# A change to a kernel

A Trainium2 kernel in raw Bass for eight cores. Each change is traced through the code before it is run; then its result is given, and at the end why.

## The inputs

The reference program's inputs, by name, type and shape, before any split over the cores:

~~~text
L0_attn_x: float32 [4, 4096, 1024]
L0_attn_wq: float32 [1024, 1024]
L0_attn_wk: float32 [256, 1024]
L0_attn_wv: float32 [256, 1024]
L0_attn_wo: float32 [1024, 1024]
L0_attn_q_norm_w: float32 [64]
L0_attn_k_norm_w: float32 [64]
L0_ffn_W_r: float32 [1024, 1024]
L0_ffn_W_k: float32 [1024, 1024]
L0_ffn_W_v: float32 [1024, 1024]
L0_ffn_mu_r: float32 [1024]
L0_ffn_mu_k: float32 [1024]
~~~

## The kernel

This version passes the check below. Parts that the changes do not touch are left out, as marked.

~~~python
import numpy as np
import concourse.bass as bass
import concourse.mybir as mybir
from concourse.bass_utils import run_bass_kernel_spmd
F32 = mybir.dt.float32
AF = mybir.ActivationFunctionType
ALU = mybir.AluOpType
D = 1024
NCH = 8
NH = 16
HD = 64
B, L = 4, 4096
CORE_T = 2048
HALO = 16
TILE = 512
NT = CORE_T // TILE
TT = TILE + HALO
BLOCKS = [(0, 112), (112, 112), (224, 112), (336, 112), (448, 64)]
NB = len(BLOCKS)
NSTEP = 2 * NB
NU = 11
NLOAD = 22
NEG = -1e30
SHIFT = 8.0
# ... lines 25 to 47 left out
KQ, QM, QL, F0, F1, R0, R1, O0, O1, W0, W1 = range(NU)
XN, XK, XR, AT, KA = range(5)
PROD = [XN, XN, XN, XK, XK, XR, XR, AT, AT, KA, KA]
LOADS = [[0, 1], [2, 3], [4], [6, 7], [8, 9], [10, 11], [12, 13], [14, 15], [16, 17], [18, 19], [20, 21]]
VLOAD = 5
def build_program():
    nc = bass.Bass("TRN2", target_bir_lowering=False, dynamic_dma_scratch_size=1024)
    xin = nc.dram_tensor("xin", [128, NCH * (CORE_T + HALO)], F32, kind="ExternalInput").ap()
    yout = nc.dram_tensor("yout", [D, CORE_T], F32, kind="ExternalOutput").ap()
    w_all = nc.dram_tensor("w_all", [NLOAD * 128, 2048], F32, kind="ExternalInput").ap()
    c_mask = nc.dram_tensor("c_mask", [128, 1792], F32, kind="ExternalInput").ap()
    c_blk = nc.dram_tensor("c_blk", [128, 128], F32, kind="ExternalInput").ap()
    c_selq = nc.dram_tensor("c_selq", [128, 64], F32, kind="ExternalInput").ap()
    c_selqt = nc.dram_tensor("c_selqt", [128, 256], F32, kind="ExternalInput").ap()
    c_vec = nc.dram_tensor("c_vec", [128, 32], F32, kind="ExternalInput").ap()
    sb = lambda name, shape: nc.alloc_sbuf_tensor(name, shape, F32).ap()
    pm = lambda name, shape: nc.alloc_psum_tensor(name, shape, F32).ap()
    xn = sb("xn", [128, NCH * TT])
    xry = sb("xry", [128, NCH * TILE])
    xkr = sb("xkr", [128, NCH * TILE])
    kact = sb("kact", [128, NCH * TILE])
    qbuf = sb("qbuf", [128, NCH * TILE])
    tbufs = [sb("tbuf0", [128, 4096]), sb("tbuf1", [128, 4096])]
    wslots = [sb("wslot0", [128, 3584]), sb("wslot1", [128, 3584]),
              sb("wslot2", [128, 3584]), sb("wslot3", [128, 3584])]
    u2bufs = [sb("u2buf0", [128, 512]), sb("u2buf1", [128, 512])]
    p5bufs = [sb("p5buf0", [128, 512]), sb("p5buf1", [128, 512])]
    kbuf = sb("kbuf", [128, 2 * TT])
# ... lines 76 to 90 left out
    vec = sb("vec", [128, 32])
    onesd = sb("onesd", [128, 128])
    ones32 = sb("ones32", [128, 32])
    psS = pm("psS", [128, 1024])
    psN = pm("psN", [128, 512])
    psO = pm("psO", [128, 512])
    psD = [pm("psD0", [128, 512]), pm("psD1", [128, 512]), pm("psD2", [128, 512]), pm("psD3", [128, 512])]
    SCALE, EPS_LN, EPS_RMS, ZERO, FIRST = (vec[:, i:i + 1] for i in range(5))
    QNW, KNW = vec[:, 5:6], vec[:, 6:7]
    MUR = [vec[:, 8 + i:9 + i] for i in range(NCH)]
    MUK = [vec[:, 16 + i:17 + i] for i in range(NCH)]
    v3 = lambda ap, n: ap.rearrange("p (c t) -> p c t", t=n)
    ch = lambda buf, ci: buf[:, TILE * ci: TILE * ci + TILE]
    xnc = lambda ci, lo, n: xn[:, TT * ci + lo: TT * ci + lo + n]
    xn3, xry3, xkr3, kact3, qbuf3 = v3(xn, TT), v3(xry, TILE), v3(xkr, TILE), v3(kact, TILE), v3(qbuf, TILE)
    kbuf3, ct3, mask4 = v3(kbuf, TT), v3(pbuf, TILE), v3(mask, 448)
    RAW = {XN: xn3[:, :, HALO:TT], XK: xkr3, XR: xry3, AT: qbuf3, KA: kact3}
    def tparts(tt, prod):
        t4 = tbufs[(5 * tt + prod) % 2].rearrange("p (k c t) -> p k c t", k=4, c=4)
        t3 = t4[:, 2] if prod == XN else RAW[prod][:, 0:4, 256:512]
        return t4[:, 0], t4[:, 1], t3, t4[:, 3]
    sqparts = [kact, tbufs[1]]
    def quarter(j, row, col):
        tok = slice(256 * col, 256 * col + 256)
        if j == KQ:
            ktok = slice(HALO + 256 * col, HALO + 256 * col + 256)
            return [(0, 256, kbuf3[:, row:row + 1, ktok]), (256, 512, qbuf3[:, 4 * row:4 * row + 1, tok])]
        if j == QM:
            return [(0, 512, qbuf3[:, 4 * row + 1:4 * row + 3, tok])]
        if j == QL:
            return [(0, 256, qbuf3[:, 4 * row + 3:4 * row + 4, tok])]
        if j in (F0, F1):
            return [(0, 512, kact3[:, 4 * row + 2 * (j - F0):4 * row + 2 * (j - F0) + 2, tok])]
        if j in (R0, R1):
            return [(0, 512, xkr3[:, 4 * row + 2 * (j - R0):4 * row + 2 * (j - R0) + 2, tok])]
        return [(0, 512, ct3[:, 2 * row:2 * row + 2, tok])]
    width = lambda j: 256 * len(LOADS[j])
    sem = lambda name: nc.semaphore(name).__enter__()
    s_const, s_vec, s_init, s_x = sem("const"), sem("vec"), sem("init"), sem("x")
    s_x0 = [[sem("x0h%dc%d" % (h, i)) for i in range(4)] for h in range(2)]
    s_wa, s_sumx0, s_sumx1 = sem("wa"), sem("sumx0"), sem("sumx1")
    s_w = [sem("w0"), sem("w1"), sem("w2"), sem("w3")]
    s_s12, s_s34 = sem("s12"), sem("s34")
    s_free = [sem("free%d" % i) for i in range(4)]
    s_p1, s_p6, s_p2, s_p7, s_p4, s_p3 = (sem(n) for n in ("p1", "p6", "p2", "p7", "p4", "p3"))
    s_p1c, s_p5, s_p5c = sem("p1c"), sem("p5"), sem("p5c")
    s_u2, s_c22, s_c11, s_c21 = sem("u2"), sem("c22"), sem("c11"), sem("c21")
    s_t = sem("tparts")
    s_xsq, s_sums, s_stat = sem("xsq"), sem("sums"), sem("stat")
    s_msq, s_var, s_std, s_xn = sem("msq"), sem("var"), sem("std"), sem("xn")
    s_lnsq, s_lnadd = sem("lnsq"), sem("lnadd")
    s_ksq, s_kss, s_kstd, s_kn = sem("ksq"), sem("kss"), sem("kstd"), sem("kn")
    s_bhd, s_kh, s_khsq, s_khss, s_khstd = sem("bhd"), sem("kh"), sem("khsq"), sem("khss"), sem("khstd")
    s_qsq, s_qss, s_qstd, s_qrec = sem("qsq"), sem("qss"), sem("qstd"), sem("qrec")
    s_bc, s_bco, s_qn = sem("bc"), sem("bco"), sem("qn")
    s_vmm, s_v, s_halo, s_xk, s_xr = sem("vmm"), sem("v"), sem("halo"), sem("xk"), sem("xr")
    s_ncopy, s_den, s_rec = sem("ncopy"), sem("den"), sem("rec")
    s_s, s_mask, s_exp, s_pv, s_att = sem("s"), sem("mask"), sem("exp"), sem("pv"), sem("att")
    s_kact, s_r = sem("kact"), sem("r")
    s_xres, s_post, s_y, s_tail = sem("xres"), sem("post"), sem("y"), sem("tail")
    PARTS = [(0, HALO + 256), (HALO + 256, 256)]
    PART_PS = [(psS[:, 0:HALO + 256], psS[:, 512:768 + HALO]), (psN[:, 0:256], psO[:, 0:256])]
    order = []
    for tt in range(NT):
        for j in range(NU):
            order += [("G1", tt, j), ("G2", tt, j), ("G3", tt, j)]
            if j == QL:
                order += [("V", tt, g) for g in range(5)] + [("BC", tt, c) for c in (0, 2, 4, 6)]
    BANK = {job: (i % 4, i // 4) for i, job in enumerate(order)}
    def sync_program(e):
        def load_w(tt, pos):
            n = NLOAD * tt + pos
            dst = wslots[n % 4][:, 0:2048]
            e.dma_start(out=dst, in_=w_all[128 * pos:128 * pos + 128, :]).then_inc(s_w[n % 4], 16)
        def x_piece(lo, n):
            return xin[:, NCH * lo:NCH * lo + NCH * n].rearrange("p (c t) -> p c t", t=n)
        def x_tile(tt):
            return x_piece(HALO + TILE * tt, TILE)
        yout3 = yout.rearrange("(c p) t -> p c t", p=128)
        for h, (lo, n) in enumerate(PARTS):
            for i in range(4):
                e.dma_start(out=xn3[:, 2 * i:2 * i + 2, lo:lo + n],
                            in_=x_piece(lo, n)[:, 2 * i:2 * i + 2, :]).then_inc(s_x0[h][i], 16)
            if h == 0:
                e.dma_start(out=vec[:, :], in_=c_vec[:, :]).then_inc(s_vec, 16)
        for n in range(2):
            e.dma_start(out=wslots[n][:, 0:1024], in_=w_all[128 * n:128 * n + 128, 0:1024]).then_inc(s_wa, 16)
        for n in range(2):
            e.dma_start(out=wslots[n][:, 1024:2048], in_=w_all[128 * n:128 * n + 128, 1024:2048]).then_inc(s_w[n], 16)
        e.dma_start(out=blk[:, :], in_=c_blk[:, :]).then_inc(s_const, 16)
        e.dma_start(out=selq[:, :], in_=c_selq[:, :]).then_inc(s_const, 16)
        e.dma_start(out=selqt[:, :], in_=c_selqt[:, :]).then_inc(s_const, 16)
        load_w(0, 2)
        load_w(0, 3)
        e.dma_start(out=mask[:, :], in_=c_mask[:, :]).then_inc(s_const, 16)
        for tt in range(NT):
            u = NU * tt
            e.wait_ge(s_p3, u + KQ + 1)
            if tt == 0:
                e.wait_ge(s_kh, 1)
            load_w(tt, 4)
            load_w(tt, 5)
            e.wait_ge(s_p3, u + QM + 1)
            load_w(tt, 6)
# ... lines 195 to 202 left out
            if tt + 1 < NT:
                e.wait_ge(s_halo, tt + 1)
                e.dma_start(out=xn3[:, :, HALO:TT], in_=x_tile(tt + 1)).then_inc(s_x, 16)
            e.wait_ge(s_p3, u + F1 + 1)
            load_w(tt, 12)
# ... lines 208 to 214 left out
            if tt == 0:
                for (lo, n), skip in zip(PARTS, (HALO, 0)):
                    e.dma_start(out=xry3[:, :, lo + skip - HALO:lo + n - HALO],
                                in_=x_piece(lo, n)[:, :, skip:n]).then_inc(s_xres, 8 * 2)
            else:
                e.dma_start(out=xry3, in_=x_tile(tt)).then_inc(s_xres, 16)
# ... lines 221 to 247 left out
    def tensor_program(e):
        def bank(job):
            b, n = BANK[job]
            if n > 0:
                e.wait_ge(s_free[b], n)
            return psD[b]
        def product(tt, j, group, quad, rhs, first):
            ps = psD[BANK[group, tt, j][0]]
            for i, pos in enumerate(LOADS[j]):
                slot = wslots[(NLOAD * tt + pos) % 4]
                for c in range(4):
                    mm = e.matmul(ps[:, 256 * i:256 * i + 256],
                                  slot[:, 512 * quad + 128 * c:512 * quad + 128 * c + 128], rhs[:, c, :],
                                  start=(first and i == 0 and c == 0), stop=(c == 3), skip_group_check=True)
            return mm
        def front(tt, j):
            prod = PROD[j]
            bank(("G1", tt, j))
            if tt == 0 and j == KQ:
                e.wait_ge(s_wa, 32)
            else:
                for pos in LOADS[j]:
                    n = NLOAD * tt + pos
                    e.wait_ge(s_w[n % 4], 16 * (n // 4 + 1))
            if j == KQ:
                e.wait_ge(s_xn, 2 * tt + 1)
            elif j == F0:
                e.wait_ge(s_xk, tt + 1)
            elif j == R0:
                e.wait_ge(s_xr, tt + 1)
            elif j == O0:
                e.wait_ge(s_att, NB * tt + NB)
            elif j == W0:
                e.wait_ge(s_kact, 4 * tt + 4)
            product(tt, j, "G1", QA11, RAW[prod][:, 0:4, 0:256], True).then_inc(s_p1, 1)
        def weighed(tt, j):
            return (NLOAD - 1) * tt + LOADS[j][-1] + (1 if j <= QL else 0)
        def p5(tt, j):
            bank(("G3", tt, j))
            e.wait_ge(s_s12, weighed(tt, j))
            e.wait_ge(s_t, 4 * (5 * tt + PROD[j]) + 1)
            product(tt, j, "G3", QS1, tparts(tt, PROD[j])[0], True).then_inc(s_p5, 1)
        def p6(tt, j):
            e.wait_ge(s_p1c, NU * tt + j + 1)
            e.wait_ge(s_t, 4 * (5 * tt + PROD[j]) + 2)
            product(tt, j, "G2", QS2, tparts(tt, PROD[j])[1], False).then_inc(s_p6, 1)
        def p2(tt, j):
            if j == KQ:
                e.wait_ge(s_xn, 2 * tt + 2)
            e.wait_ge(s_p1c, NU * tt + j + 1)
            product(tt, j, "G1", QA12, RAW[PROD[j]][:, 4:8, 0:256], False).then_inc(s_p2, 1)
        def p7(tt, j):
            e.wait_ge(s_u2, NU * tt + j + 1)
            e.wait_ge(s_t, 4 * (5 * tt + PROD[j]) + 3)
            e.wait_ge(s_s34, weighed(tt, j))
            product(tt, j, "G2", QS3, tparts(tt, PROD[j])[2], False).then_inc(s_p7, 1)
        def p4(tt, j):
            e.wait_ge(s_c22, NU * tt + j + 1)
            e.wait_ge(s_t, 4 * (5 * tt + PROD[j]) + 4)
            product(tt, j, "G2", QA22, tparts(tt, PROD[j])[3], False).then_inc(s_p4, 1)
        def p4_last(tt, j):
            e.wait_ge(s_mask, NSTEP * tt + NSTEP)
            e.wait_ge(s_t, 4 * (5 * tt + PROD[j]) + 4)
            t4 = tparts(tt, PROD[j])[3]
            for i, pos in enumerate(LOADS[j]):
                slot = wslots[(NLOAD * tt + pos) % 4]
                for c in range(4):
                    mm = e.matmul(psS[:, 512 * i:512 * i + 256],
                                  slot[:, 512 * QA22 + 128 * c:512 * QA22 + 128 * c + 128], t4[:, c, :],
                                  start=(c == 0), stop=(c == 3))
                mm.then_inc(s_tail, 1)
        def p3(tt, j):
            e.wait_ge(s_p5c, NU * tt + j + 1)
            product(tt, j, "G3", QS4, RAW[PROD[j]][:, 4:8, 256:512], False).then_inc(s_p3, 1)
        def values_mm(tt, g):
            qoff, qlen = BLOCKS[g]
            ps = bank(("V", tt, g))
            n = NLOAD * tt + VLOAD
            wv = wslots[n % 4]
            if g == 0:
                e.wait_ge(s_w[n % 4], 16 * (n // 4 + 1))
            for ci in range(NCH):
                mm = e.matmul(ps[0:qlen + HALO, 0:256], xnc(ci, qoff, qlen + HALO),
                              wv[:, 256 * ci:256 * ci + 256], start=(ci == 0), stop=(ci == NCH - 1))
            mm.then_inc(s_vmm, 1)
        def scores(tt, st):
# ... lines 334 to 340 left out
            for par in range(2):
                q4 = qbuf3[64 * par:64 * par + 64, pair:8:2, qoff:qoff + qlen]
                mm = e.matmul(psS[0:kw, 512 * par:512 * par + 4 * qlen],
                              kbuf[64 * par:64 * par + 64, TT * pair + qoff:TT * pair + qoff + kw],
                              q4, start=True, stop=True)
            mm.then_inc(s_s, 1)
        def weigh(tt, st):
# ... lines 348 to 354 left out
            for par in range(2):
                p4 = pbuf[0:kw, 1024 * (st % 2) + 448 * par:1024 * (st % 2) + 448 * par + 4 * qlen]
                mm = e.matmul(psN[64 * par:64 * par + 64, 0:4 * qlen],
                              vbuf[0:kw, 256 * (st // 2) + 128 * pair + 64 * par:256 * (st // 2) + 128 * pair + 64 * par + 64],
                              p4, start=True, stop=True)
            mm.then_inc(s_pv, 1)
            if pair == 1:
                if tt + st > 1:
                    e.wait_ge(s_rec, NB * tt + st // 2)
                for par in range(2):
                    for k in range(2):
                        g = 32 * (2 * par + k)
                        mm = e.matmul(psO[g:g + 32, 0:4 * qlen], ones32[0:kw, :],
                                      pbuf[0:kw, 1024 * k + 448 * par:1024 * k + 448 * par + 4 * qlen],
                                      start=True, stop=True)
                mm.then_inc(s_den, 1)
        def attend(tt, st):
            if st + 1 < NSTEP:
                scores(tt, st + 1)
            weigh(tt, st)
        e.wait_ge(s_init, 1)
        for i in range(4):
            e.matmul(psD[BANK["G2", 0, KQ][0]][:, 128 * i:128 * i + 128], onesd[:, :], onesd[:, :],
                     start=(i == 0), stop=(i == 3), skip_group_check=True)
        for h, (lo, n) in enumerate(PARTS):
            for ci in range(NCH):
                e.wait_ge(s_xsq, NCH * h + ci + 1)
                e.matmul(PART_PS[h][1], onesd[:, :], sqparts[h][:, n * ci:n * ci + n],
                         start=(ci == 0), stop=(ci == NCH - 1))
            e.wait_ge((s_sumx0, s_sumx1)[h], 1)
            e.matmul(PART_PS[h][0], onesd[:, :], sumx[:, lo:lo + n], start=True, stop=True).then_inc(s_stat, 1)
        front(0, KQ)
        for tt in range(NT):
            if tt == 0:
                p2(tt, KQ)
                slot = wslots[0]
                e.wait_ge(s_bhd, 1)
                for i, (quad, rhs) in enumerate(((QA11, xn3[:, 0:4, 0:HALO]), (QA12, xn3[:, 4:8, 0:HALO]))):
                    for c in range(4):
                        e.matmul(psN[:, 0:HALO], slot[:, 512 * quad + 128 * c:512 * quad + 128 * c + 128],
                                 rhs[:, c, :], start=(i == 0 and c == 0), stop=(i == 1 and c == 3))
                e.wait_ge(s_s12, 1)
                for i, (quad, rhs) in enumerate(((QS1, xn3[:, 0:4, 0:HALO]), (QA22, v3(bhd, HALO)))):
                    for c in range(4):
                        mm = e.matmul(psO[:, 0:HALO], slot[:, 512 * quad + 128 * c:512 * quad + 128 * c + 128],
                                      rhs[:, c, :], start=(i == 0 and c == 0), stop=(i == 1 and c == 3))
                mm.then_inc(s_kh, 1)
            p5(tt, KQ)
            p6(tt, KQ)
            if tt > 0:
                p2(tt, KQ)
            p7(tt, KQ)
            front(tt, QM)
            p4(tt, KQ)
            p3(tt, KQ)
            if tt == 0:
                e.wait_ge(s_const, 64)
            p5(tt, QM)
            p6(tt, QM)
            for ko in range(2):
                e.wait_ge(s_ksq, tt + 1)
                e.matmul(psS[:, 512 * ko:512 * ko + 512], blk[:, :], ch(ksq, ko),
                         start=True, stop=True).then_inc(s_kss, 1)
            if tt == 0:
                e.wait_ge(s_khsq, 1)
                e.matmul(psN[:, 0:2 * HALO], blk[:, :], khs[:, :], start=True, stop=True).then_inc(s_khss, 1)
            p2(tt, QM)
            p7(tt, QM)
            front(tt, QL)
            p4(tt, QM)
            p3(tt, QM)
            p5(tt, QL)
            p6(tt, QL)
            p2(tt, QL)
            p7(tt, QL)
            values_mm(tt, 0)
            p4(tt, QL)
            p3(tt, QL)
            values_mm(tt, 1)
            e.wait_ge(s_qsq, 3 * tt + 3)
            if tt == 0:
                e.wait_ge(s_khstd, 1)
            for par in range(2):
                for i in range(4):
                    mm = e.matmul(psN[32 * i:32 * i + 32, :], selq[:, 32 * par:32 * par + 32],
                                  ch(kact, 2 * i + par), start=(par == 0), stop=(par == 1))
            mm.then_inc(s_qss, 1)
# ... lines 442 to 444 left out
            for i in range(4):
                ps = bank(("BC", tt, 2 * i))
                e.matmul(ps[:, :], selqt[32 * i:32 * i + 32, 0:128], qstd[32 * i:32 * i + 32, :],
                         start=True, stop=True).then_inc(s_bc, 1)
            e.wait_ge(s_kstd, tt + 1)
            for i in range(4):
                ps = [psS[:, 0:512], psS[:, 512:1024], psN[:, :], psO[:, :]][i]
                e.matmul(ps, selqt[32 * i:32 * i + 32, 128:256], qstd[32 * i:32 * i + 32, :],
                         start=True, stop=True).then_inc(s_bco, 1)
            front(tt, F0)
            p5(tt, F0)
            scores(tt, 0)
            p6(tt, F0)
            p2(tt, F0)
            attend(tt, 0)
            p7(tt, F0)
# ... lines 461 to 467 left out
            attend(tt, 3)
            p2(tt, F1)
            p7(tt, F1)
            attend(tt, 4)
# ... lines 472 to 498 left out
            if tt + 1 < NT:
                e.wait_ge(s_sums, tt + 1)
                e.matmul(psN[:, :], onesd[:, :], sumx[:, HALO:TT], start=True, stop=True)
                e.matmul(psO[:, :], onesd[:, :], sumsq[:, HALO:TT], start=True, stop=True).then_inc(s_stat, 1)
            p4(tt, O0)
            p3(tt, O0)
# ... lines 505 to 519 left out
    def vector_program(e):
        def bcast(row, n):
            return row.unsqueeze(1).broadcast_to([128, n, row.shape[1]])
        def c22(tt, j):
            n, b = NU * tt + j, BANK["G2", tt, j][0]
            if j > O0:
                e.drain()
            e.wait_ge(s_p7, n + 1)
            e.wait_ge(s_p5c, n + 1)
            for lo, hi, dst in quarter(j, 1, 1):
                op = e.tensor_tensor(dst, v3(psD[b][:, lo:hi], 256), v3(p5bufs[n % 2][:, lo:hi], 256), op=ALU.add)
            op.then_inc(s_c22, 1)
        def c12(tt, j):
            n, b = NU * tt + j, BANK["G3", tt, j][0]
            e.wait_ge(s_p3, n + 1)
            for lo, hi, dst in quarter(j, 0, 1):
                op = e.tensor_tensor(dst, v3(psD[b][:, lo:hi], 256), v3(u2bufs[n % 2][:, lo:hi], 256), op=ALU.add)
            op.then_inc(s_free[b], 1)
        def t12(tt, prod):
            raw, (t1, t2, _, _) = RAW[prod], tparts(tt, prod)
            e.tensor_tensor(t1, raw[:, 0:4, 256:512], raw[:, 0:4, 0:256], op=ALU.subtract).then_inc(s_t, 1)
            e.drain()
            e.tensor_tensor(t2, raw[:, 4:8, 256:512], t1, op=ALU.subtract).then_inc(s_t, 1)
        def t3(tt, prod):
            raw = RAW[prod]
            e.tensor_tensor(tparts(tt, prod)[2], raw[:, 4:8, 256:512], raw[:, 0:4, 256:512],
                            op=ALU.subtract).then_inc(s_t, 1)
        def t4(tt, prod):
            _, t2, _, t4_ = tparts(tt, prod)
            e.drain()
            e.tensor_tensor(t4_, RAW[prod][:, 4:8, 0:256], t2, op=ALU.subtract).then_inc(s_t, 1)
        def shift_diff(c):
            e.tensor_tensor(xry3[:, c:c + 2, :], xn3[:, c:c + 2, HALO:TT], xn3[:, c:c + 2, HALO - 1:TT - 1],
                            op=ALU.subtract)
        def mix(dst, mu, ci):
            return e.scalar_tensor_tensor(ch(dst, ci), ch(xry, ci), mu[ci], xnc(ci, HALO - 1, TILE),
                                          op0=ALU.mult, op1=ALU.add)
        def k_reciprocal(i):
            e.reciprocal(ksq[:, 256 * i:256 * i + 256], ksq[:, 256 * i:256 * i + 256])
        def v_copy(tt, g):
            b, n = BANK["V", tt, g]
            kw = BLOCKS[g][1] + HALO
            e.wait_ge(s_vmm, 5 * tt + g + 1)
            e.tensor_copy(vbuf[0:kw, 256 * g:256 * g + 256], psD[b][0:kw, 0:256]).then_inc(s_free[b], 1)
        def add_mask(tt, st):
# ... lines 565 to 571 left out
            for par in range(2):
                sc = v3(psS[0:kw, 512 * par:512 * par + 4 * qlen], qlen)
                mk = v3(mask[0:kw, 896 * pair + 448 * par:896 * pair + 448 * par + 448], 112)[:, :, 0:qlen]
                pb = v3(pbuf[0:kw, 1024 * (st % 2) + 448 * par:1024 * (st % 2) + 448 * par + 4 * qlen], qlen)
                op = e.scalar_tensor_tensor(pb, sc, SCALE[0:kw, :], mk, op0=ALU.mult, op1=ALU.add)
            op.then_inc(s_mask, 1)
        def denominators(tt, b):
            qlen = BLOCKS[b][1]
            e.drain()
            e.wait_ge(s_den, NB * tt + b + 1)
            e.reciprocal(rden[:, 0:4 * qlen], psO[:, 0:4 * qlen]).then_inc(s_rec, 1)
        def normalise(tt, b, k):
            qoff, qlen = BLOCKS[b]
            e.wait_ge(s_ncopy, NSTEP * tt + 2 * b + k + 1)
            e.drain()
            for row in range(0, 128, 32):
                g = 64 * (row // 64) + 32 * k
                q = qbuf3[row:row + 32, k:8:2, qoff:qoff + qlen]
                op = e.tensor_tensor(q, q, v3(rden[g:g + 32, 0:4 * qlen], qlen), op=ALU.mult)
            if k == 1:
                op.then_inc(s_att, 1)
        def post_o(tt, j):
            if j == O0:
                e.wait_ge(s_xres, 16 * (tt + 2))
            e.drain()
            for row in range(2):
                y = xry3[:, 4 * row + 2 * (j - O0):4 * row + 2 * (j - O0) + 2, :]
                e.tensor_tensor(y, y, ct3[:, 2 * row:2 * row + 2, :], op=ALU.add).then_inc(s_post, 1)
        def post_w(tt, j, row, lo, hi):
            e.wait_ge(s_r, 4 * tt + 4)
            e.wait_ge(s_c11 if row == 0 else s_c21, 4 * tt + 2 + j - W0 + 1)
            e.drain()
            st = slice(4 * row + 2 * (j - W0), 4 * row + 2 * (j - W0) + 2)
            c = ct3[:, 2 * row:2 * row + 2, lo:hi]
            e.tensor_tensor(c, c, xkr3[:, st, lo:hi], op=ALU.mult)
            e.drain()
            e.tensor_tensor(xry3[:, st, lo:hi], xry3[:, st, lo:hi], c, op=ALU.add).then_inc(s_post, 1)
        def sums_x(i):
            x3, s3 = xn3[:, :, HALO:TT], v3(ksq, TILE)
            if i == 0:
                e.tensor_tensor(s3, x3[:, 0:2, :], x3[:, 2:4, :], op=ALU.add)
            elif i < 3:
                e.drain()
                e.tensor_tensor(s3, s3, x3[:, 2 + 2 * i:4 + 2 * i, :], op=ALU.add)
            else:
                e.drain()
                e.tensor_tensor(sumx[:, HALO:TT], ch(ksq, 0), ch(ksq, 1), op=ALU.add)
        def ln_variance(n, ps, lo, hi):
            e.wait_ge(s_msq, n)
            e.scalar_tensor_tensor(lnb[:, lo:hi], ps, EPS_LN, lna[:, lo:hi],
                                   op0=ALU.add, op1=ALU.subtract).then_inc(s_var, 1)
        def ln_centre(c0, c1, ps, lo, hi):
            x = xn3[:, c0:c1, lo:hi]
            e.tensor_tensor(x, x, bcast(ps, c1 - c0), op=ALU.subtract)
        def ln_reciprocal(n, lo, hi):
            e.wait_ge(s_std, n)
            e.reciprocal(lnb[:, lo:hi], lna[:, lo:hi])
        def ln_scale(c0, c1, lo, hi):
            x = xn3[:, c0:c1, lo:hi]
            return e.tensor_tensor(x, x, bcast(lnb[:, lo:hi], c1 - c0), op=ALU.mult)
        e.memset(onesd[:, :], 1.0 / float(D))
        e.memset(ones32[:, :], 1.0).then_inc(s_init, 1)
        (l0, n0), (l1, n1) = PARTS
        acc = v3(ksq[:, 0:2 * n0], n0)
        e.wait_ge(s_x0[0][0], 16)
        e.wait_ge(s_x0[0][1], 16)
        e.tensor_tensor(acc, xn3[:, 0:2, 0:n0], xn3[:, 2:4, 0:n0], op=ALU.add)
        for i in range(2, 4):
            e.wait_ge(s_x0[0][i], 16)
            e.drain()
            e.tensor_tensor(acc, acc, xn3[:, 2 * i:2 * i + 2, 0:n0], op=ALU.add)
        e.drain()
        e.tensor_tensor(sumx[:, 0:n0], acc[:, 0], acc[:, 1], op=ALU.add).then_inc(s_sumx0, 1)
        e.wait_ge(s_vec, 16)
        ln_variance(1, PART_PS[0][1], 0, n0)
        ln_centre(0, 4, PART_PS[0][0], 0, n0)
        ln_reciprocal(1, 0, n0)
        e.drain()
        ln_scale(0, 4, 0, n0).then_inc(s_xn, 1)
        ln_variance(2, PART_PS[1][1], l1, TT)
        ln_centre(4, 8, PART_PS[0][0], 0, n0)
        e.drain()
        ln_scale(4, 8, 0, n0).then_inc(s_xn, 1)
        ln_centre(0, 8, PART_PS[1][0], l1, TT)
        e.drain()
        e.tensor_tensor(v3(bhd, HALO), xn3[:, 4:8, 0:HALO], xn3[:, 0:4, 0:HALO], op=ALU.subtract).then_inc(s_bhd, 1)
        ln_reciprocal(2, l1, TT)
        e.drain()
        ln_scale(0, 8, l1, TT)
        e.drain()
        t12(0, XN)
        t3(0, XN)
        t4(0, XN)
        for tt in range(NT):
            c22(tt, KQ)
            if tt > 0:
                e.wait_ge(s_y, 96 * tt)
            shift_diff(0)
            shift_diff(2)
            shift_diff(4)
            e.drain()
            mix(xkr, MUK, 0)
            c12(tt, KQ)
            shift_diff(6)
            mix(xkr, MUK, 1)
            e.drain()
            for ci in range(2, 6):
                mix(xkr, MUK, ci)
            c22(tt, QM)
            for ci in range(6, 8):
                op = mix(xkr, MUK, ci)
            op.then_inc(s_xk, 1)
            e.wait_ge(s_kstd, tt + 1)
            k_reciprocal(0)
            c12(tt, QM)
            for ci in range(4):
                mix(xry, MUR, ci)
            c22(tt, QL)
            for ci in range(4, 8):
                op = mix(xry, MUR, ci)
            op.then_inc(s_xr, 1)
            c12(tt, QL)
# ... lines 694 to 698 left out
            if tt == 0:
# ... lines 700 to 702 left out
                e.scalar_tensor_tensor(kbuf3[:, :, 0:HALO], kbuf3[:, :, 0:HALO], KNW,
                                       v3(khs, HALO), op0=ALU.mult, op1=ALU.mult)
            e.drain()
            e.scalar_tensor_tensor(kbuf3[:, :, HALO:TT], kbuf3[:, :, HALO:TT], KNW,
                                   v3(ksq, TILE), op0=ALU.mult, op1=ALU.mult).then_inc(s_kn, 1)
            v_copy(tt, 2)
            e.wait_ge(s_qstd, tt + 1)
            e.reciprocal(qstd[:, :], qstd[:, :]).then_inc(s_qrec, 1)
            v_copy(tt, 3)
            t12(tt, XK)
            v_copy(tt, 4)
            e.drain().then_inc(s_v, 1)
            e.tensor_copy(xn3[:, :, 0:HALO], xn3[:, :, TILE:TT]).then_inc(s_halo, 1)
            for i in range(4):
                b = BANK["BC", tt, 2 * i][0]
# ... lines 718 to 772 left out
            if tt + 1 < NT:
                e.wait_ge(s_lnsq, 2 * tt + 1)
                e.drain()
                e.tensor_tensor(ksq[:, :], pbuf[:, 0:1024], pbuf[:, 1024:2048], op=ALU.add).then_inc(s_lnadd, 1)
            c12(tt, R1)
            if tt + 1 < NT:
# ... lines 779 to 782 left out
            if tt + 1 < NT:
                e.drain()
                e.tensor_tensor(sumsq[:, HALO:TT], ch(ksq, 0), ch(ksq, 1), op=ALU.add).then_inc(s_sums, 1)
                t4(tt, AT)
            e.wait_ge(s_kact, 4 * tt + 4)
# ... lines 788 to 807 left out
            if tt + 1 < NT:
                e.drain()
                ln_scale(0, 4, HALO, TT).then_inc(s_xn, 1)
                ln_scale(4, 8, HALO, TT).then_inc(s_xn, 1)
            c22(tt, W0)
            for j in (W0, W1):
# ... lines 814 to 823 left out
        for i in range(2):
# ... lines 825 to 827 left out
            e.drain()
            e.tensor_tensor(xry3[:, st, 0:256], xry3[:, st, 0:256], ct3[:, 2 + i, 0:256], op=ALU.add).then_inc(s_post, 1)
    def scalar_program(e):
        def p1_copy(tt, j):
            w = width(j)
            b, n = BANK["G2", tt, j]
            e.wait_ge(s_p1, NU * tt + j + 1)
            if n > 0:
                e.wait_ge(s_free[b], n)
            e.copy(psD[b][:, 0:w], psD[BANK["G1", tt, j][0]][:, 0:w]).then_inc(s_p1c, 1)
        def p5_copy(tt, j):
            w, n = width(j), NU * tt + j
            e.wait_ge(s_p5, n + 1)
            if n > 1:
                e.wait_ge(s_c22, n - 1)
            e.copy(p5bufs[n % 2][:, 0:w], psD[BANK["G3", tt, j][0]][:, 0:w]).then_inc(s_p5c, 1)
        def u2(tt, j):
            w, n = width(j), NU * tt + j
            e.wait_ge(s_p6, n + 1)
            if n > 1:
                b, k = BANK["G3", (n - 2) // NU, (n - 2) % NU]
                e.wait_ge(s_free[b], k + 1)
            e.copy(u2bufs[n % 2][:, 0:w], psD[BANK["G2", tt, j][0]][:, 0:w]).then_inc(s_u2, 1)
        def evacuate(j):
            return AF.Relu if j in (F0, F1) else AF.Copy
        def c11(tt, j):
            b = BANK["G1", tt, j][0]
            e.wait_ge(s_p2, NU * tt + j + 1)
            if j == O0 and tt + 1 < NT:
                e.wait_ge(s_sums, tt + 1)
            if j > O0:
                e.wait_ge(s_post, 10 * tt + (2, 4, 7)[j - O1])
            for lo, hi, dst in quarter(j, 0, 0):
                op = e.activation(dst, v3(psD[b][:, lo:hi], 256), evacuate(j))
            op.then_inc(s_free[b], 1)
            if j >= O0:
                e.drain().then_inc(s_c11, 1)
        def c21(tt, j):
            b = BANK["G2", tt, j][0]
            if tt + 1 == NT and j == W1:
                e.wait_ge(s_c22, NU * tt + j + 1)
            else:
                e.wait_ge(s_p4, NU * tt + j + 1)
            for lo, hi, dst in quarter(j, 1, 0):
                op = e.activation(dst, v3(psD[b][:, lo:hi], 256), evacuate(j))
            op.then_inc(s_free[b], 1)
            if j >= O0:
                e.drain().then_inc(s_c21, 1)
        def finished(tt, j):
            b, n = BANK["G3", tt, j]
            e.wait_ge(s_free[b], n + 1)
            e.drain()
        def exps(tt, st):
            qlen = BLOCKS[st // 2][1]
            kw = qlen + HALO
            e.wait_ge(s_mask, NSTEP * tt + st + 1)
            pb = v3(pbuf[0:kw, 1024 * (st % 2):1024 * (st % 2) + 896], 448)[:, :, 0:4 * qlen]
            bias = FIRST if tt == 0 and st < 2 else ZERO
            e.activation(pb, pb, AF.Exp, bias=bias[0:kw, :]).then_inc(s_exp, 1)
        def take(tt, st):
            qoff, qlen = BLOCKS[st // 2]
            e.wait_ge(s_pv, NSTEP * tt + st + 1)
            e.copy(qbuf3[:, st % 2:8:2, qoff:qoff + qlen], v3(psN[:, 0:4 * qlen], qlen)).then_inc(s_ncopy, 1)
        def square_relu(tt, j, row):
            if row == 0:
                finished(tt, j)
            k = kact3[:, 4 * row + 2 * (j - F0):4 * row + 2 * (j - F0) + 2, :]
            e.activation(k[:, :, 256:512], k[:, :, 256:512], AF.Relu)
            e.drain()
            e.activation(k, k, AF.Square).then_inc(s_kact, 1)
        def sigmoid(tt, j):
            finished(tt, j)
            for row in range(2):
                r = xkr3[:, 4 * row + 2 * (j - R0):4 * row + 2 * (j - R0) + 2, :]
                e.activation(r, r, AF.Sigmoid).then_inc(s_r, 1)
        def ln_square(n, ps, lo, hi):
            e.wait_ge(s_stat, n)
            e.activation(lna[:, lo:hi], ps, AF.Square).then_inc(s_msq, 1)
        def ln_std(n, lo, hi):
            e.wait_ge(s_var, n)
            e.activation(lna[:, lo:hi], lnb[:, lo:hi], AF.Sqrt).then_inc(s_std, 1)
        e.wait_ge(s_init, 1)
        e.activation(qstd[:, 0:32], ones32[:, :], AF.Square)
        for h, (lo, n) in enumerate(PARTS):
            for ci in range(NCH):
                e.wait_ge(s_x0[h][ci // 2], 16)
                e.activation(sqparts[h][:, n * ci:n * ci + n], xnc(ci, lo, n), AF.Square).then_inc(s_xsq, 1)
                if h == 1 and ci == 2:
                    ln_square(1, PART_PS[0][0], 0, PARTS[0][1])
                elif h == 1 and ci == 4:
                    ln_std(1, 0, PARTS[0][1])
        ln_square(2, PART_PS[1][0], PARTS[1][0], TT)
        ln_std(2, PARTS[1][0], TT)
        e.wait_ge(s_vec, 16)
        p1_copy(0, KQ)
        for tt in range(NT):
            p5_copy(tt, KQ)
            u2(tt, KQ)
            c11(tt, KQ)
            p1_copy(tt, QM)
            c21(tt, KQ)
            finished(tt, KQ)
            e.activation(v3(ksq, TILE), kbuf3[:, :, HALO:TT], AF.Square).then_inc(s_ksq, 1)
            if tt == 0:
                e.wait_ge(s_kh, 1)
                for ko in range(2):
                    ps = (psN, psO)[ko]
                    e.copy(kbuf[:, TT * ko:TT * ko + HALO], ps[:, 0:HALO])
                    op = e.activation(khs[:, HALO * ko:HALO * ko + HALO], ps[:, 0:HALO], AF.Square)
                op.then_inc(s_khsq, 1)
            e.activation(kact3[:, 0:8:4, :], qbuf3[:, 0:8:4, :], AF.Square).then_inc(s_qsq, 1)
            p5_copy(tt, QM)
            u2(tt, QM)
            c11(tt, QM)
            e.wait_ge(s_kss, 2 * tt + 2)
            e.activation(ksq[:, :], psS[:, :], AF.Sqrt, bias=EPS_RMS).then_inc(s_kstd, 1)
            if tt == 0:
                e.wait_ge(s_khss, 1)
                e.activation(khs[:, :], psN[:, 0:2 * HALO], AF.Sqrt, bias=EPS_RMS).then_inc(s_khstd, 1)
            p1_copy(tt, QL)
            c21(tt, QM)
            finished(tt, QM)
            for row in range(2):
                st = slice(4 * row + 1, 4 * row + 3)
                op = e.activation(kact3[:, st, :], qbuf3[:, st, :], AF.Square)
            op.then_inc(s_qsq, 1)
            p5_copy(tt, QL)
            u2(tt, QL)
            c11(tt, QL)
            c21(tt, QL)
            finished(tt, QL)
            e.activation(kact3[:, 3:8:4, :], qbuf3[:, 3:8:4, :], AF.Square).then_inc(s_qsq, 1)
            e.wait_ge(s_qss, tt + 1)
            e.activation(qstd[:, :], psN[:, :], AF.Sqrt, bias=EPS_RMS).then_inc(s_qstd, 1)
            p1_copy(tt, F0)
            exps(tt, 0)
# ... lines 964 to 1002 left out
            if tt + 1 < NT:
# ... lines 1004 to 1006 left out
                e.wait_ge(s_den, NB * tt + NB)
                e.activation(v3(pbuf, TILE), xn3[:, 0:4, HALO:TT], AF.Square).then_inc(s_lnsq, 1)
            p5_copy(tt, R1)
            u2(tt, R1)
# ... lines 1011 to 1013 left out
            if tt + 1 < NT:
                e.wait_ge(s_lnadd, tt + 1)
                e.activation(v3(pbuf, TILE), xn3[:, 4:8, HALO:TT], AF.Square).then_inc(s_lnsq, 1)
            sigmoid(tt, R1)
            p5_copy(tt, O0)
# ... lines 1019 to 1022 left out
            if tt + 1 < NT:
                ln_square(tt + 3, psN[:, :], HALO, TT)
                ln_std(tt + 3, HALO, TT)
            p5_copy(tt, O1)
# ... lines 1027 to 1032 left out
            c11(tt, W0)
            p1_copy(tt, W1)
            c21(tt, W0)
            p5_copy(tt, W1)
            u2(tt, W1)
            c11(tt, W1)
            if tt + 1 < NT:
                p1_copy(tt + 1, KQ)
            c21(tt, W1)
    def gpsimd_program(e):
        def weight_sums(n, first, second):
            a11, a12, a22, a21, s1, s2, s4 = (wslots[n % 4][:, 512 * i:512 * i + 512] for i in range(7))
            if first:
                e.tensor_tensor(s1, a21, a22, op=ALU.add)
                e.drain()
                e.tensor_tensor(s2, s1, a11, op=ALU.subtract).then_inc(s_s12, 1)
            if second:
                e.tensor_tensor(a21, a11, a21, op=ALU.subtract)
                e.drain()
                e.tensor_tensor(s4, a12, s2, op=ALU.subtract).then_inc(s_s34, 1)
        lo, n = PARTS[1]
        acc = v3(u2bufs[0], n)
        e.wait_ge(s_x0[1][0], 16)
        e.wait_ge(s_x0[1][1], 16)
        e.tensor_tensor(acc, xn3[:, 0:2, lo:lo + n], xn3[:, 2:4, lo:lo + n], op=ALU.add)
        for i in range(2, 4):
            e.wait_ge(s_x0[1][i], 16)
            e.drain()
            e.tensor_tensor(acc, acc, xn3[:, 2 * i:2 * i + 2, lo:lo + n], op=ALU.add)
        e.drain()
        e.tensor_tensor(sumx[:, lo:lo + n], acc[:, 0], acc[:, 1], op=ALU.add).then_inc(s_sumx1, 1)
        e.wait_ge(s_wa, 32)
        for n in range(2):
            e.wait_ge(s_w[n], 16)
            weight_sums(n, True, False)
        for n in range(2):
            weight_sums(n, False, True)
        for tt in range(NT):
            for pos in range(2 if tt == 0 else 0, NLOAD):
                if pos == VLOAD:
                    continue
                n = NLOAD * tt + pos
                if n == 2:
                    e.wait_ge(s_t, 2)
                e.wait_ge(s_w[n % 4], 16 * (n // 4 + 1))
                weight_sums(n, True, True)
    with nc.Block() as block:
        block.sync(sync_program)
        block.tensor(tensor_program)
        block.vector(vector_program)
# ... lines 1083 to 1085 left out
_NC_CACHE = [None]
def kernel(L0_attn_x, L0_attn_wq, L0_attn_wk, L0_attn_wv, L0_attn_wo,
# ... lines 1088 to 1090 left out
    def units(w, half):
        w = np.asarray(w, dtype=np.float32)
        out = []
        for u in range(half // 128):
            quads = [w[r * half + 128 * u:r * half + 128 * u + 128, 512 * c:512 * c + 512]
                     for r, c in ((0, 0), (0, 1), (1, 1), (1, 0))]
            q = np.stack([a.T.reshape(4, 128, 128) for a in quads])
            out.append(q.transpose(2, 0, 1, 3).reshape(128, 2048))
        return out
    wv = np.asarray(L0_attn_wv, dtype=np.float32).T.reshape(NCH, 128, 256).transpose(1, 0, 2).reshape(128, 2048)
    w_all = np.ascontiguousarray(np.concatenate(
        units(L0_attn_wk, 128) + units(L0_attn_wq, 512) + [wv] + units(L0_ffn_W_k, 512)
# ... lines 1103 to 1105 left out
    for c in range(8):
# ... lines 1107 to 1111 left out
        else:
            xcore = xt[:, CORE_T - HALO: 2 * CORE_T]
        x3 = xcore.reshape(NCH, 128, CORE_T + HALO).transpose(1, 0, 2)
        cuts = [0, HALO + 256] + [HALO + TILE * t for t in range(1, NT + 1)]
        xcore = np.concatenate([x3[:, :, a:b].reshape(128, -1) for a, b in zip(cuts[:-1], cuts[1:])], axis=1)
# ... lines 1117 to 1120 left out
        vec[:, 5] = np.tile(np.asarray(L0_attn_q_norm_w, dtype=np.float32), 2)
        vec[:, 6] = np.tile(np.asarray(L0_attn_k_norm_w, dtype=np.float32), 2)
# ... lines 1123 to 1139 left out
~~~

## The check

Each version is built for the chip and then run in the instruction-level simulator with its race detector on. The run must end, and the outputs must be finite and agree with the reference within bounds. A version can fail by a data race, a semaphore race, a deadlock, NaN or inf, wrong values, a read of memory that it has not written, or a refusal by the build. The simulator fills memory that was never written with NaN and refuses most reads of bytes that still belong to an earlier tile. The race detector takes semaphore waits and drains, with what follows from them, as order. Queue order serves between TensorE's matmuls and transposes, except in the row-tile case below; on another engine it does not order a compute instruction's write after an earlier compute instruction's read, whatever the distance. It also counts as data races, when nothing orders them, two engines on one PSUM bank and 32-partition quadrant, reads included; two matmuls from different row tiles of one tiling mode into one bank and quadrant; and two Pool instructions in which different Q7 cores both read or both write the same 16 partitions, the cores being counted from each operand's start partition. A wait on an engine's compute instruction covers its earlier compute instructions. Most reads of SBUF or PSUM bytes last written under another tensor's name are refused, padding included.

## Change 1, to the kernel above

~~~diff
--- before.py
+++ after.py
@@ -109,6 +109,7 @@
         t4 = tbufs[(5 * tt + prod) % 2].rearrange("p (k c t) -> p k c t", k=4, c=4)
         t3 = t4[:, 2] if prod == XN else RAW[prod][:, 0:4, 256:512]
         return t4[:, 0], t4[:, 1], t3, t4[:, 3]
+    XSTAGE = [xry, xkr]
     sqparts = [kact, tbufs[1]]
     def quarter(j, row, col):
         tok = slice(256 * col, 256 * col + 256)
@@ -127,7 +128,7 @@
     width = lambda j: 256 * len(LOADS[j])
     sem = lambda name: nc.semaphore(name).__enter__()
     s_const, s_vec, s_init, s_x = sem("const"), sem("vec"), sem("init"), sem("x")
-    s_x0 = [[sem("x0h%dc%d" % (h, i)) for i in range(4)] for h in range(2)]
+    s_x0 = [[sem("x0h%dc%d" % (h, i)) for i in range(2)] for h in range(2)]
     s_wa, s_sumx0, s_sumx1 = sem("wa"), sem("sumx0"), sem("sumx1")
     s_w = [sem("w0"), sem("w1"), sem("w2"), sem("w3")]
     s_s12, s_s34 = sem("s12"), sem("s34")
@@ -168,9 +169,9 @@
             return x_piece(HALO + TILE * tt, TILE)
         yout3 = yout.rearrange("(c p) t -> p c t", p=128)
         for h, (lo, n) in enumerate(PARTS):
-            for i in range(4):
-                e.dma_start(out=xn3[:, 2 * i:2 * i + 2, lo:lo + n],
-                            in_=x_piece(lo, n)[:, 2 * i:2 * i + 2, :]).then_inc(s_x0[h][i], 16)
+            for i in range(2):
+                e.dma_start(out=XSTAGE[h][:, 4 * n * i:4 * n * i + 4 * n],
+                            in_=xin[:, NCH * lo + 4 * n * i:NCH * lo + 4 * n * i + 4 * n]).then_inc(s_x0[h][i], 16)
             if h == 0:
                 e.dma_start(out=vec[:, :], in_=c_vec[:, :]).then_inc(s_vec, 16)
         for n in range(2):
@@ -386,13 +387,14 @@
         front(0, KQ)
         for tt in range(NT):
             if tt == 0:
-                p2(tt, KQ)
                 slot = wslots[0]
-                e.wait_ge(s_bhd, 1)
+                e.wait_ge(s_xn, 2)
                 for i, (quad, rhs) in enumerate(((QA11, xn3[:, 0:4, 0:HALO]), (QA12, xn3[:, 4:8, 0:HALO]))):
                     for c in range(4):
-                        e.matmul(psN[:, 0:HALO], slot[:, 512 * quad + 128 * c:512 * quad + 128 * c + 128],
+                        e.matmul(psS[:, 0:HALO], slot[:, 512 * quad + 128 * c:512 * quad + 128 * c + 128],
                                  rhs[:, c, :], start=(i == 0 and c == 0), stop=(i == 1 and c == 3))
+                p2(tt, KQ)
+                e.wait_ge(s_bhd, 1)
                 e.wait_ge(s_s12, 1)
                 for i, (quad, rhs) in enumerate(((QS1, xn3[:, 0:4, 0:HALO]), (QA22, v3(bhd, HALO)))):
                     for c in range(4):
@@ -411,12 +413,13 @@
                 e.wait_ge(s_const, 64)
             p5(tt, QM)
             p6(tt, QM)
+            if tt == 0:
+                e.wait_ge(s_khsq, 1)
             for ko in range(2):
                 e.wait_ge(s_ksq, tt + 1)
                 e.matmul(psS[:, 512 * ko:512 * ko + 512], blk[:, :], ch(ksq, ko),
                          start=True, stop=True).then_inc(s_kss, 1)
             if tt == 0:
-                e.wait_ge(s_khsq, 1)
                 e.matmul(psN[:, 0:2 * HALO], blk[:, :], khs[:, :], start=True, stop=True).then_inc(s_khss, 1)
             p2(tt, QM)
             p7(tt, QM)
@@ -632,34 +635,44 @@
         e.memset(onesd[:, :], 1.0 / float(D))
         e.memset(ones32[:, :], 1.0).then_inc(s_init, 1)
         (l0, n0), (l1, n1) = PARTS
+        x0, x1 = (v3(XSTAGE[h][:, 0:NCH * n], n) for h, (_, n) in enumerate(PARTS))
         acc = v3(ksq[:, 0:2 * n0], n0)
         e.wait_ge(s_x0[0][0], 16)
-        e.wait_ge(s_x0[0][1], 16)
-        e.tensor_tensor(acc, xn3[:, 0:2, 0:n0], xn3[:, 2:4, 0:n0], op=ALU.add)
+        e.tensor_tensor(acc, x0[:, 0:2, :], x0[:, 2:4, :], op=ALU.add)
         for i in range(2, 4):
-            e.wait_ge(s_x0[0][i], 16)
-            e.drain()
-            e.tensor_tensor(acc, acc, xn3[:, 2 * i:2 * i + 2, 0:n0], op=ALU.add)
+            e.wait_ge(s_x0[0][1], 16)
+            e.drain()
+            e.tensor_tensor(acc, acc, x0[:, 2 * i:2 * i + 2, :], op=ALU.add)
         e.drain()
         e.tensor_tensor(sumx[:, 0:n0], acc[:, 0], acc[:, 1], op=ALU.add).then_inc(s_sumx0, 1)
         e.wait_ge(s_vec, 16)
+        def centre_first(h, c0, c1):
+            lo, n = PARTS[h]
+            e.tensor_tensor(xn3[:, c0:c1, lo:lo + n], (x0, x1)[h][:, c0:c1, :], bcast(PART_PS[h][0], c1 - c0),
+                            op=ALU.subtract)
         ln_variance(1, PART_PS[0][1], 0, n0)
-        ln_centre(0, 4, PART_PS[0][0], 0, n0)
+        centre_first(0, 0, 4)
         ln_reciprocal(1, 0, n0)
         e.drain()
         ln_scale(0, 4, 0, n0).then_inc(s_xn, 1)
-        ln_variance(2, PART_PS[1][1], l1, TT)
-        ln_centre(4, 8, PART_PS[0][0], 0, n0)
+        centre_first(0, 4, 8)
         e.drain()
         ln_scale(4, 8, 0, n0).then_inc(s_xn, 1)
-        ln_centre(0, 8, PART_PS[1][0], l1, TT)
+        ln_variance(2, PART_PS[1][1], l1, TT)
+        centre_first(1, 0, 4)
         e.drain()
         e.tensor_tensor(v3(bhd, HALO), xn3[:, 4:8, 0:HALO], xn3[:, 0:4, 0:HALO], op=ALU.subtract).then_inc(s_bhd, 1)
         ln_reciprocal(2, l1, TT)
         e.drain()
-        ln_scale(0, 8, l1, TT)
+        ln_scale(0, 4, l1, TT)
         e.drain()
-        t12(0, XN)
+        raw, (t1, t2, _, _) = RAW[XN], tparts(0, XN)
+        e.tensor_tensor(t1, raw[:, 0:4, 256:512], raw[:, 0:4, 0:256], op=ALU.subtract).then_inc(s_t, 1)
+        centre_first(1, 4, 8)
+        e.drain()
+        ln_scale(4, 8, l1, TT)
+        e.drain()
+        e.tensor_tensor(t2, raw[:, 4:8, 256:512], t1, op=ALU.subtract).then_inc(s_t, 1)
         t3(0, XN)
         t4(0, XN)
         for tt in range(NT):
@@ -910,8 +923,8 @@
         e.activation(qstd[:, 0:32], ones32[:, :], AF.Square)
         for h, (lo, n) in enumerate(PARTS):
             for ci in range(NCH):
-                e.wait_ge(s_x0[h][ci // 2], 16)
-                e.activation(sqparts[h][:, n * ci:n * ci + n], xnc(ci, lo, n), AF.Square).then_inc(s_xsq, 1)
+                e.wait_ge(s_x0[h][ci // 4], 16)
+                e.activation(sqparts[h][:, n * ci:n * ci + n], XSTAGE[h][:, n * ci:n * ci + n], AF.Square).then_inc(s_xsq, 1)
                 if h == 1 and ci == 2:
                     ln_square(1, PART_PS[0][0], 0, PARTS[0][1])
                 elif h == 1 and ci == 4:
@@ -931,7 +944,7 @@
             if tt == 0:
                 e.wait_ge(s_kh, 1)
                 for ko in range(2):
-                    ps = (psN, psO)[ko]
+                    ps = (psS, psO)[ko]
                     e.copy(kbuf[:, TT * ko:TT * ko + HALO], ps[:, 0:HALO])
                     op = e.activation(khs[:, HALO * ko:HALO * ko + HALO], ps[:, 0:HALO], AF.Square)
                 op.then_inc(s_khsq, 1)
@@ -1051,14 +1064,13 @@
                 e.drain()
                 e.tensor_tensor(s4, a12, s2, op=ALU.subtract).then_inc(s_s34, 1)
         lo, n = PARTS[1]
-        acc = v3(u2bufs[0], n)
+        acc, x1 = v3(u2bufs[0], n), v3(XSTAGE[1][:, 0:NCH * n], n)
         e.wait_ge(s_x0[1][0], 16)
-        e.wait_ge(s_x0[1][1], 16)
-        e.tensor_tensor(acc, xn3[:, 0:2, lo:lo + n], xn3[:, 2:4, lo:lo + n], op=ALU.add)
+        e.tensor_tensor(acc, x1[:, 0:2, :], x1[:, 2:4, :], op=ALU.add)
         for i in range(2, 4):
-            e.wait_ge(s_x0[1][i], 16)
-            e.drain()
-            e.tensor_tensor(acc, acc, xn3[:, 2 * i:2 * i + 2, lo:lo + n], op=ALU.add)
+            e.wait_ge(s_x0[1][1], 16)
+            e.drain()
+            e.tensor_tensor(acc, acc, x1[:, 2 * i:2 * i + 2, :], op=ALU.add)
         e.drain()
         e.tensor_tensor(sumx[:, lo:lo + n], acc[:, 0], acc[:, 1], op=ALU.add).then_inc(s_sumx1, 1)
         e.wait_ge(s_wa, 32)
~~~

### Trace

1. Hunks in the diff's order.
 - `XSTAGE = [xry, xkr]` names two existing buffers.
 - `s_x0` becomes two semaphores per half.
 - Sync: two DMAs per half into `XSTAGE[h]`, not four into `xn3`.
 - Tensor, tt=0: the QA11/QA12 halo group moves before `p2`, into `psS[:, 0:16]`, after `s_xn` 2; `s_bhd` is waited after `p2`.
 - Tensor, QM: `s_khsq` is waited before the `blk` matmuls.
 - Vector prologue: sums from `x0`, `centre_first`, `ln_variance(2)` later, second half centred and scaled in two groups, `t12(0, XN)` inlined.
 - Scalar: squares read `XSTAGE`; the halo copy reads `psS`.
 - Gpsimd: sums read `x1`.

2. DMA shapes. Half 0 has lo=0, n=272: destinations are columns 0:1088 and 1088:2176 of `xry` (4096 wide), sources the same columns of `xin`. Half 1 has lo=272, n=256: destinations 0:1024 and 1024:2048 of `xkr`, sources 2176:3200 and 3200:4224. `x_piece` gives the layout "p (c t)" with t=n, so each DMA carries four whole chunks. `cuts` starts `[0, HALO + 256, HALO + 512]`, which agrees. In bounds and correctly laid out.

3. Staged reads before landing? Scalar chunk ci waits `s_x0[h][ci // 4]`, and chunks 0..3 are DMA 0. Vector's first add reads chunks 0:4 after `s_x0[0][0]`; i=2,3 read 4:6 and 6:8 after `s_x0[0][1]`. Gpsimd does the same with `s_x0[1]`. `centre_first(1, ...)` reads `xkr` with no direct DMA wait on Vector, but `ln_variance(2)` waits `s_msq` 2, from Scalar's `ln_square(2)`, issued after all eight half-1 squares and their waits. Landing is covered. Only `xry[:, 0:2176]` and `xkr[:, 0:2048]` are read, all written.

4. Is `xn` fully written? Half 0 centres chunks 0:4 and 4:8 over columns 0:272, half 1 both groups over 272:528. The 16 halo columns are in half 0.
 Each centre is followed by a drain before its scale. For (0,0,4), `ln_reciprocal(1)` is between and the drain follows it. For (1,0,4), the first drain precedes `bhd` and a second follows `ln_reciprocal(2)`. For (1,4,8), a drain stands directly between. Reciprocals are drained before use, and `lnb[0:272]` and `lnb[272:528]` are disjoint.

5. `bhd` reads columns 0:16 of both chunk groups after `ln_scale(4, 8, 0, n0)` and the drain that follows `centre_first(1, 0, 4)`. The values are scaled.
 Inlined `t1` reads chunks 0:4 at 272:528 and 16:272; `ln_scale(0, 4, l1, TT)` plus a drain precede it. `t2` reads chunks 4:8 at 272:528 and `t1`, after `ln_scale(4, 8, l1, TT)` and a drain. `t3` reads chunks 0:8 already drained; `t4` drains itself. `s_t` still gets four increments. The new locals `raw, t1, t2, _` do not shadow the functions `t3`, `t4` or `t12`. Generator unpacking gives `x0` with t=272 and `x1` with t=256.

6. Write after read on the stages. `shift_diff(0)` writes `xry`, last read by Vector in `centre_first(0, 4, 8)`; several drains follow that read. Scalar's half-0 squares precede `ln_square(1)`, whose `s_msq` Vector awaited.
 `mix(xkr, MUK, 0)` writes `xkr`. Vector's `centre_first(1, 4, 8)` is drained. Scalar's squares are covered by `s_msq` 2. Gpsimd's reads are covered by `s_sumx1` → Tensor's `s_stat` 2 → `s_msq` 2, with a drain before the sum that increments. The tt=0 residual DMA into `xry` stands behind waits in left-out lines, but it comes after the mixes of `xry` in the kernel's flow; the staging accesses end before those mixes. No new ordering is asked of the unseen lines.

7. Does the new `psS` halo group collide? Bank 0 of `psS` held the half-0 means. Its readers are Scalar `ln_square(1)` (before `s_msq` 1, hence before `s_xn`) and Vector `centre_first(0, 0, 4)` and `(0, 4, 8)`. `ln_scale(4, 8, 0, n0).then_inc(s_xn, 1)` is later on Vector, and Tensor waits `s_xn` 2. The wait covers earlier Vector instructions, so the bank is idle. Afterwards Vector reads `psO` and `psN`, not `psS`.
 The group opens with start=True and closes in the same bank; `p2`'s accumulation is in a `psD` bank. The Trainium skill's PSUM page limits a start's clearing to its own bank and quadrants, so `front`'s partial sum survives.
 Operands: QA11/QA12 are the first 1024 columns of slot 0, covered by `s_wa` 32 in `front`.

8. `psO` halo group: Vector's `ln_variance(2)` reads `psO`, and `s_bhd` comes later on Vector; Tensor waits `s_bhd` 1. `psN`: Vector's last prologue read is `centre_first(1, 4, 8)`, now after `s_bhd`, which would collide if the halo still used `psN`. It no longer does. The next `psN` write is the `khs` matmul, behind `p6(0, KQ)`, which waits `s_t` 2, incremented after that read. Closed.
 Scalar's `ln_square(2)` read of `psN` against Vector's read: `ln_variance(2)` waits `s_msq` 2 before either `centre_first(1, ...)`. No overlap of readers.

9. Halo consumer. Scalar waits `s_kh` 1, on the last `psO` matmul, covering the earlier `psS` group, then copies and squares `psS[:, 0:16]`. No Tensor write to `psS` bank 0 lies between: the next is the `blk` matmul ko=0, now behind `s_khsq` 1, attached to the last ko=1 activation, covering the ko=0 reads. Closed by the moved wait. `khs` for its own matmul is covered by the same wait.

10. Deadlock? Tensor at `s_xn` 2 needs `s_std` 1: Scalar issues `ln_std(1)` after half-1 chunk 4, needing only DMA and `s_var` 1. Vector's `s_msq` 2 needs `s_stat` 2, which Tensor issues before `front`. `p2` needs `s_p1c` 1: Scalar's `p1_copy` follows `ln_std(2)`, needing `s_var` 2, which Vector issues after `s_xn` 2 without needing Tensor's halo. Then `s_khsq` needs `s_kh`, `s_ksq` and c12 of KQ, hence `p3(0, KQ)`, earlier in Tensor's queue; Scalar reaches it before `p5_copy(QM)`, while Tensor's `p5` and `p6` of QM need `p1_copy(0, QM)`, earlier still. Gpsimd's n=2 wait on `s_t` 2 depends only on Vector. No cycle.

11. Legality. `centre_first` takes one SBUF and one PSUM input, both at partition 0, fp32. The halo matmul writes 16 columns of one bank. Gpsimd touches SBUF only, all operands at partition 0. `s_x0` sees one 16 per semaphore. No memory is added.

12. Nothing remains open. The riskiest new access is the halo group in `psS`, with its later overwrite by `blk`; `e.wait_ge(s_xn, 2)` closes the first side and the earlier `e.wait_ge(s_khsq, 1)` the second. The forecast is a pass.

Verdict before the run: it passes the check (chance of passing: 92 in 100).

### Result

The version passed the check. It also gave the right result on a Trainium2 chip.

## Why change 1 passed

A near version failed with a data race:

~~~text
PsumBankConflict: PSUM bank conflict (core 0): PE WRITE(psN) and the earlier Activation READ(psN) both use PSUM bank 2, partitions 0-31, and nothing orders them: the earlier instruction is Activation instruction #20 and engine PE is only synchronized with Activation instructions through #19.
Prior Instruction I-5473 : ACT Activation out=[dt.float32@lna_set+272:[[528, 128], [1, 256]]] in=[dt.float32@psN_set:[[512, 128], [1, 256]], 0, 1, 0] func=ActivationFunctionType.Square  update:S[msq]++1
[cut]
~~~

From that version to this one:

~~~diff
--- before.py
+++ after.py
@@ -392,5 +392,5 @@
                 for i, (quad, rhs) in enumerate(((QA11, xn3[:, 0:4, 0:HALO]), (QA12, xn3[:, 4:8, 0:HALO]))):
                     for c in range(4):
-                        e.matmul(psN[:, 256:256 + HALO], slot[:, 512 * quad + 128 * c:512 * quad + 128 * c + 128],
+                        e.matmul(psS[:, 0:HALO], slot[:, 512 * quad + 128 * c:512 * quad + 128 * c + 128],
                                  rhs[:, c, :], start=(i == 0 and c == 0), stop=(i == 1 and c == 3))
                 p2(tt, KQ)
@@ -414,4 +414,6 @@
             p5(tt, QM)
             p6(tt, QM)
+            if tt == 0:
+                e.wait_ge(s_khsq, 1)
             for ko in range(2):
                 e.wait_ge(s_ksq, tt + 1)
@@ -419,5 +421,4 @@
                          start=True, stop=True).then_inc(s_kss, 1)
             if tt == 0:
-                e.wait_ge(s_khsq, 1)
                 e.matmul(psN[:, 0:2 * HALO], blk[:, :], khs[:, :], start=True, stop=True).then_inc(s_khss, 1)
             p2(tt, QM)
@@ -944,5 +945,5 @@
                 e.wait_ge(s_kh, 1)
                 for ko in range(2):
-                    ps = (psN, psO)[ko]
+                    ps = (psS, psO)[ko]
                     e.copy(kbuf[:, TT * ko:TT * ko + HALO], ps[:, 0:HALO])
                     op = e.activation(khs[:, HALO * ko:HALO * ko + HALO], ps[:, 0:HALO], AF.Square)
~~~

The halo matmuls are the tightest place. They now run after `e.wait_ge(s_xn, 2)`. That count comes from `ln_scale(4, 8, 0, n0)`, which now stands before `ln_variance(2, ...)` on Vector. So it carries `s_msq` 1 but not `s_msq` 2, and `ln_square(2, PART_PS[1][0], ...)` may still be reading `psN[:, 0:256]`.

The near version wrote `psN[:, 256:256 + HALO]` there. The message names this pair: Activation #20, the Square that updates `msq`, against a PE write to `psN`. Counting Scalar's activations, #19 is the last half-1 square, which Tensor knows through `s_xsq`. Different columns do not help: the message and the Trainium skill's PSUM page both judge by bank and quadrant.

`psS[:, 0:HALO]` lies in the bank of the half-0 means. `ln_square(1)` and both half-0 `centre_first` calls read it before `s_xn` 2. The later `blk` matmul overwrites that bank, so `e.wait_ge(s_khsq, 1)` moved above it; `s_ksq` precedes the halo copy and would not cover it. In the kernel before, the halo group waited for `s_bhd`, behind `ln_variance(2, ...)` and the old single `ln_centre(0, 8, ...)`.

The trace in hindsight. Steps 7 and 9 decided it, closing both sides of the halo group in `psS`. Step 8 names Vector's `centre_first(1, 4, 8)` as the reader that would collide in `psN`; the run reported Scalar's `ln_square(2)`, which the trace did not test against `s_xn` 2.

Step 10 is false in "needing only DMA and `s_var` 1": Scalar's queue before `ln_std(1)` also waits `s_init` 1 and, in `ln_square(1)`, `s_stat` 1. Both are met without the halo, so no cycle arises. Its "depends only on Vector" is too narrow in the same way: before `s_t` 2 Vector waits `s_msq` 2 and `s_std` 2 from Scalar, and behind them stand Tensor's `s_stat` 2 and Gpsimd's own earlier `s_sumx1`; these too are met without the halo.

Step 6 rested partly on left-out lines for the residual DMA into `xry`. The pass settles that, and the absence of deadlock, for the simulator; the chip run gave the right result.

To carry over. When a matmul group moves to an earlier semaphore wait, list each other engine's last access, read or write, to its target PSUM bank and quadrants and check that the new wait covers it, then check that later accesses to the bank by other engines, reads included, are ordered after the group, and that the bank's next writer is ordered after the group's readers.
